# A change to a kernel

A Trainium2 kernel in raw Bass. Each change is traced through the code before it is run; then its result is given, and at the end why.

## The inputs

From the reference program:

~~~python
kernel_name = 'mk_decoder_postln_d2_seqx_r4_184c0b'
~~~

The reference program's inputs, by name, type and shape:

~~~text
x: float32 [1, 2048, 256]
ctx_768: float32 [1, 1601, 192]
L0_attn_conv_w: float32 [256, 1, 3, 3]
L0_attn_pe_w: float32 [256, 256]
L0_attn_qkv_w: float32 [768, 256]
L0_attn_out_w: float32 [256, 256]
L0_xattn_w_q: float32 [256, 1024]
L0_xattn_w_k: float32 [192, 1024]
L0_xattn_w_v: float32 [192, 1024]
L0_xattn_w_out: float32 [1024, 256]
L0_xattn_b_out: float32 [256]
L0_ffn_norm_weight: float32 [256]
L0_ffn_router_weight: float32 [16, 256]
L0_ffn_router_bias: float32 [16]
L0_ffn_fc1_weight: float32 [16, 1024, 256]
L0_ffn_fc1_bias: float32 [16, 1024]
L0_ffn_fc2_weight: float32 [16, 256, 1024]
L0_ffn_fc2_bias: float32 [16, 256]
L1_attn_wq: float32 [256, 2, 128]
L1_attn_wk: float32 [256, 2, 128]
L1_attn_wv: float32 [256, 2, 128]
L1_attn_wo: float32 [2, 128, 256]
L1_xattn_w_q: float32 [256, 256]
L1_xattn_b_q: float32 [256]
L1_xattn_w_k: float32 [192, 256]
L1_xattn_b_k: float32 [256]
L1_xattn_w_v: float32 [192, 256]
L1_xattn_b_v: float32 [256]
L1_xattn_w_o: float32 [256, 256]
L1_xattn_b_o: float32 [256]
L1_ffn_routing_token: float32 [256]
L1_ffn_gamma_light: float32 [256]
L1_ffn_w1_light: float32 [256, 128]
L1_ffn_b1_light: float32 [128]
L1_ffn_w2_light: float32 [128, 256]
L1_ffn_b2_light: float32 [256]
L1_ffn_gamma_heavy: float32 [256]
L1_ffn_w1_heavy: float32 [256, 1024]
L1_ffn_b1_heavy: float32 [1024]
L1_ffn_w2_heavy: float32 [1024, 256]
L1_ffn_b2_heavy: float32 [256]
~~~

## The kernel

This version passes the check below. Parts that the changes do not touch are left out, as marked.

~~~python
import concourse.bass as bass
import numpy as np
from concourse import mybir
from contextlib import ExitStack
F32 = mybir.dt.float32
BF16 = mybir.dt.bfloat16
F32R = mybir.dt.float32r
U32 = mybir.dt.uint32
ALU = mybir.AluOpType
ACT = mybir.ActivationFunctionType
AX = mybir.AxisListType
P = 128
T = 2048
D = 256
NT = T // P
# ... lines 16 to 19 left out
NC_ = (CTX + P - 1) // P
# ... lines 21 to 26 left out
        self.eng, self.sem, self.n = eng, sem, 0
# ... lines 28 to 40 left out
class Mem:
    def __init__(self, nc, ctx, sems):
        self.nc, self.ctx, self.sems = nc, ctx, sems
    def sb(self, name, shape, dt=F32):
        return self.ctx.enter_context(self.nc.sbuf_tensor(name, shape, dt))
    def ps(self, name, shape, dt=F32):
        return self.ctx.enter_context(self.nc.psum_tensor(name, shape, dt))
    def sem(self, name):
        self.sems.append(self.nc.alloc_semaphore(name=name))
        return self.sems[-1]
def l0_attention_heads(nc, A, G, sems):
    H, HD = 16, 16
    with ExitStack() as ctx:
# ... lines 54 to 60 left out
        with ExitStack() as c1:
            m1 = Mem(nc, c1, sems)
# ... lines 63 to 92 left out
            def rows_of(queue, x, cs, cols, sem):
                for c in cs:
                    mine = slice(16 * (c % 8), 16 * (c % 8) + 16)
                    if x == "q":
                        for a in range(2):
                            queue.dma_start(qT[64 * a:64 * a + HD, c, cols], qp[mine, c // 8, cols]).then_inc(sem, 16)
                    else:
                        a, spot = c % 8 // 4, 4 * (c // 8) + c % 4
                        queue.dma_start(kT[64 * a:64 * a + HD, spot, cols], kp[mine, c // 8, cols]).then_inc(sem, 16)
            first, rest = slice(0, 512), slice(512, T)
            with nc.Block() as block:
# ... lines 104 to 131 left out
                def _(dve):
                    def conv(n):
                        cols = slice(n * 512, (n + 1) * 512)
                        for j in range(DJ):
                            nc.vector.tensor_scalar(xc[:, j, cols], xp[:, j, n * 512:n * 512 + 512], cw[:, j, 0:1],
                                                    None, ALU.mult).then_inc(s_tap, 1)
# ... lines 138 to 144 left out
                    def embed(n):
                        dve.wait_ge(s_conv, 2 * n + 2)
                        for j in range(DJ):
                            dve.wait_ge(s_full, place["xs", n, j] + 1)
                            nc.vector.tensor_tensor(xs[:, j, n * 512:(n + 1) * 512], bank(("xs", n, j))[:, :],
                                                    xc[:, j, n * 512:(n + 1) * 512], ALU.add).then_inc(s_xs, 1)
# ... lines 151 to 209 left out
        with ExitStack() as c2:
            m2 = Mem(nc, c2, sems)
            NS = H * 16
            NU = 4
            rows = [m2.sb(f"rows{i}", [P, T], BF16) for i in range(NU)]
            prT = [m2.sb(f"prT{i}", [P, 16, P], BF16) for i in range(NU)]
            mx = [m2.sb(f"mx{i}", [P, 2], BF16) for i in range(NU)]
# ... lines 217 to 222 left out
            s_sc, s_rd, s_mx = m.sem("a_scores"), m.sem("a_rounded"), m.sem("a_max")
# ... lines 224 to 233 left out
            with nc.Block() as block:
# ... lines 235 to 288 left out
                def _(dve):
                    def rounded(n, u, half):
                        wait(dve, s_tp, 2 * (n - NU) + 2, n - NU)
                        dve.wait_ge(s_sc, 2 * n + half + 1)
                        nc.vector.tensor_scalar(rows[u][:, half * 1024:(half + 1) * 1024], pS[half][:, :],
                                                1.0, None, ALU.mult, ALU.max,
                                                accum_out=mx[u][:, half:half + 1]).then_inc(s_rd, 1)
                    def maximum(n, u):
                        dve.wait_ge(s_rd, 2 * n + 2)
                        nc.vector.tensor_tensor(mb[u][:, :], mx[u][:, 0:1], mx[u][:, 1:2], ALU.max).then_inc(s_mx, 1)
# ... lines 299 to 310 left out
                    def step(n, u):
                        first = isinstance(n, int) and n == 0
# ... lines 313 to 330 left out
                def _(pool):
                    def step(n, u):
                        pool.wait_ge(s_mx, n + 1)
                        pool.sem_inc(s_go, 1)
                        for half in range(2):
                            r = rows[u][:, half * 1024:(half + 1) * 1024]
                            nc.gpsimd.tensor_scalar(r, r, -1.0, mb[u][:, 0:1], ALU.mult, ALU.add).then_inc(s_df, 1)
# ... lines 338 to 351 left out
    G.ident = m.sb("ident", [P, P])
    G.ident_b = m.sb("ident_b", [P, P], BF16)
    G.ones = m.sb("ones", [P, P])
    G.ones_b = m.sb("ones_b", [P, P], BF16)
    G.scratch = m.sb("scratch", [P, 1])
def identities(nc, pool, G, s_set):
    nc.gpsimd.memset(G.ident[:, :], 0.0).then_inc(s_set, 1)
# ... lines 359 to 364 left out
    nc.gpsimd.tensor_copy(G.ident_b[:, :], G.ident[:, :]).then_inc(s_set, 1)
    pool.wait_ge(s_set, 5)
def l0_attention_out(nc, A, G, sems):
    with ExitStack() as ctx:
# ... lines 369 to 378 left out
        s_w, s_c, s_eps = m.sem("p0_w"), m.sem("p0_ctx"), m.sem("p0_eps")
# ... lines 380 to 383 left out
        with nc.Block() as block:
# ... lines 385 to 446 left out
            def _(act):
# ... lines 448 to 452 left out
                def deviation(c):
                    g = slice(4 * c, 4 * c + 4)
                    act.wait_ge(s_mv, 4 * c + 4)
                    nc.scalar.activation(sd[:, g], mv[:, g, 1], ACT.Sqrt, bias=eps[:, :]).then_inc(s_sd, 1)
# ... lines 457 to 467 left out
                act.wait_ge(s_eps, 1)
# ... lines 469 to 481 left out
            def _(dve):
                def statistics(c):
                    for b in range(2):
                        t = 4 * c + 2 * b
                        both = G.xN[:, t:t + 2, :]
                        dve.wait_ge(s_y, 2 * c + b + 1)
                        nc.vector.tensor_tensor(both, pY[b][:, :, :], both, ALU.add).then_inc(s_add, 1)
# ... lines 489 to 493 left out
                def normalised(c):
# ... lines 495 to 498 left out
                    for t in range(4 * c, 4 * c + 4):
                        nc.vector.tensor_scalar(G.xN[:, t, :], G.xN[:, t, :], mv[:, t, 0:1], rstd[:, t:t + 1],
                                                ALU.subtract, ALU.mult).then_inc(s_nm, 1)
                nc.vector.memset(eps[:, :], LN_EPS).then_inc(s_eps, 1)
# ... lines 503 to 515 left out
def l0_cross_heads(nc, A, G, sems):
# ... lines 517 to 524 left out
    NP = 4
# ... lines 526 to 531 left out
        before = done(g, kt - 1) if kt else done(g - 1, NK - 1)
# ... lines 533 to 549 left out
    first = [("k", 0, r) for r in range(4)] + [("q", 0), ("q", 1)]
# ... lines 551 to 562 left out
    with ExitStack() as ctx:
# ... lines 564 to 584 left out
        on = [m.sb(f"x0on{i}", [P, QG]) for i in range(2)]
# ... lines 586 to 611 left out
        with nc.Block() as block:
# ... lines 613 to 642 left out
            def _(pool):
# ... lines 644 to 652 left out
                for t in range(NT):
                    nc.gpsimd.tensor_tensor(G.xN[:, t, :], G.xN[:, t, :], bo[:, :], ALU.add).then_inc(s_res, 1)
# ... lines 655 to 776 left out
            def _(dve):
# ... lines 778 to 786 left out
                def maximum(name):
# ... lines 788 to 792 left out
                    if i % MX == MX - 1:
# ... lines 794 to 797 left out
                        nc.vector.tensor_reduce(nm[g % 2][:, :], hm[g % 2][:, :, :, :].rearrange("p a t n -> p (a t) n"),
                                                AX.X, ALU.min).then_inc(s_nm, 1)
# ... lines 800 to 811 left out
                def normalise(g):
# ... lines 813 to 816 left out
                    nc.vector.tensor_tensor(on[g % 2][:, :], oc[:, :], rc[:, :], ALU.mult).then_inc(s_on, 1)
# ... lines 818 to 826 left out
                def added(name):
# ... lines 828 to 834 left out
                    both = G.xN[:, t:t + 2, :].rearrange("p t d -> p (t d)")
# ... lines 836 to 912 left out
def l1_cross_heads(nc, A, G, sems):
# ... lines 914 to 926 left out
        before = done(u, kt - 1) if kt else done(u - 1, STEPS - 1)
# ... lines 928 to 949 left out
    first = [(x, 0, r) for x in ("k", "q") for r in range(4)] + [("v", t) for t in range(NC_)]
# ... lines 951 to 959 left out
    with ExitStack() as ctx:
# ... lines 961 to 965 left out
        bias = m.sb("x1bias", [P, 4])
# ... lines 967 to 990 left out
        s_rc, s_wo, s_bo, s_res, s_eps = (m.sem("x1" + k) for k in ("_recip", "_wo", "_bo", "_biasadded", "_epsset"))
# ... lines 992 to 1008 left out
        with nc.Block() as block:
            @block.sync
            def _(sp):
# ... lines 1012 to 1014 left out
                sp.dma_start(bias[:, :], A["x1_bqk"]).then_inc(s_in, 16)
# ... lines 1016 to 1020 left out
                def stack(j):
# ... lines 1022 to 1026 left out
                    for a in range(2):
                        mine = slice(32 * (j % 4) + 16 * a, 32 * (j % 4) + 16 * a + 16)
                        sp.dma_start(sq[j % 2][64 * a + 48:64 * a + 49, :].bitcast(F32), zero[:, :]).then_inc(s_stack[j % 2], 16)
                        for dst, parts in ((sk[j % 2], (kh, kl, kh)), (sq[j % 2], (qh, qh, ql))):
                            for i, part in enumerate(parts):
                                sp.dma_start(dst[64 * a + 16 * i:64 * a + 16 * i + 16, :].bitcast(F32),
                                             part[mine, :].bitcast(F32)).then_inc(s_stack[j % 2], 16)
# ... lines 1034 to 1043 left out
            def _(pool):
# ... lines 1045 to 1060 left out
                for t in range(NT):
                    nc.gpsimd.tensor_tensor(G.xN[:, t, :], G.xN[:, t, :], bo[:, :], ALU.add).then_inc(s_res, 1)
            @block.tensor
            def _(pe_):
# ... lines 1065 to 1154 left out
                for u in range(HALVES):
                    for kt in range(STEPS):
                        mine = units_in(u, kt)
# ... lines 1158 to 1169 left out
            def _(dve):
# ... lines 1171 to 1179 left out
                def maximum(name):
# ... lines 1181 to 1187 left out
                    if i % MX == MX - 1:
# ... lines 1189 to 1193 left out
                        nc.vector.tensor_reduce(nm[u % 2][:, :], hm[u % 2][:, :, :, :].rearrange("p a t n -> p (a t) n"),
                                                AX.X, ALU.min).then_inc(s_nm, 1)
# ... lines 1196 to 1225 left out
                def added(name):
# ... lines 1227 to 1233 left out
                    both = G.xN[:, t:t + 2, :].rearrange("p t d -> p (t d)")
# ... lines 1235 to 1241 left out
                def normalised(c):
# ... lines 1243 to 1246 left out
                    for t in range(4 * c, 4 * c + 4):
                        nc.vector.tensor_scalar(G.xN[:, t, :], G.xN[:, t, :], mv[:, t, 0:1], rstd[:, t:t + 1],
                                                ALU.subtract, ALU.mult).then_inc(s_nd, 1)
                nc.vector.memset(eps[:, :], LN_EPS).then_inc(s_eps, 1)
# ... lines 1251 to 1269 left out
            def _(act):
                def high(name):
# ... lines 1272 to 1278 left out
                    nc.scalar.activation((qh if x == "q" else kh)[:, c0:c1], bank(name)[:, 0:c1 - c0], ACT.Identity,
                                         bias=bias[:, b:b + 1]).then_inc(s_hi, 1)
# ... lines 1281 to 1307 left out
                def deviation(c):
                    g = slice(4 * c, 4 * c + 4)
                    act.wait_ge(s_mv, 4 * c + 4)
                    nc.scalar.activation(sd[:, g], mv[:, g, 1], ACT.Sqrt, bias=eps[:, :]).then_inc(s_sd, 1)
                act.wait_ge(s_eps, 1)
# ... lines 1313 to 1340 left out
def l1_self_attention(nc, A, G, sems, acc_d):
    H, HD = 2, 128
    NG = T // QG
    NX = NG * H
    NP = 4
# ... lines 1346 to 1373 left out
    first = project(0) + maxima(0) + project(1) + [("shift", 0)]
# ... lines 1375 to 1378 left out
    with ExitStack() as ctx:
# ... lines 1380 to 1411 left out
        s_rot, s_set, s_eps = [m.sem(f"a1_tables{c}") for c in range(NG)], m.sem("a1_masks"), m.sem("a1_epsset")
# ... lines 1413 to 1433 left out
        with nc.Block() as block:
# ... lines 1435 to 1459 left out
            def _(pool):
# ... lines 1461 to 1463 left out
                nc.gpsimd.affine_select(out=mq[:, :], in_=mq[:, :], compare_op=ALU.is_ge, fill=-BIG,
                                        base=0, pattern=[[-1, P]], channel_multiplier=1).then_inc(s_set, 1)
                nc.gpsimd.affine_select(out=mk[:, :], in_=mk[:, :], compare_op=ALU.is_ge, fill=-BIG,
                                        base=0, pattern=[[1, P]], channel_multiplier=-1).then_inc(s_set, 1)
                for n, (x, u) in enumerate(steps):
                    total, both = acc[x % 2], pr[n % NP]
                    done = sums_done(n)
                    pool.wait_ge(s_ex, n + 1)
                    if u == 0:
                        if x >= 2:
                            wait_filled(pool, ("sum", x - 2))
                        if x >= H:
                            nc.gpsimd.tensor_tensor(total[:, :], both[:, 0, :], both[:, 1, :], ALU.add)\
                                .then_inc(s_pa, 1)
                        else:
                            nc.gpsimd.tensor_copy(total[:, :], both[:, 0, :]).then_inc(s_pa, 1)
                    for a in range(2):
# ... lines 1481 to 1484 left out
                        nc.gpsimd.tensor_tensor(total[:, c:], total[:, c:], both[:, a, c:], ALU.add).then_inc(s_pa, 1)
            @block.tensor
            def _(pe_):
# ... lines 1488 to 1508 left out
                def maximum(name):
# ... lines 1510 to 1515 left out
                    else:
# ... lines 1517 to 1519 left out
                        here = slice(i * P, (i + 1) * P)
# ... lines 1521 to 1547 left out
                def transposes(name):
                    _, c, b = name
                    for i in range(2):
                        t = 4 * c + 2 * b + i
                        pe_.wait_ge(s_nd if name[0] == "x" else s_nd3, t + 1)
                        for j in range(DJ):
                            mm = nc.tensor.transpose(bank(name)[:, j * 2 * P + i * P:j * 2 * P + (i + 1) * P],
                                                     G.xN[:, t, j * P:(j + 1) * P], G.ident[:, :])
# ... lines 1556 to 1562 left out
                def scores(n):
# ... lines 1564 to 1570 left out
                    for a in range(2):
                        kt = 2 * u + a
                        c = min(column(x, kt), 2 * P)
                        keys, o = slice(kt * P, (kt + 1) * P), pST[n % 2][:, a, c:]
# ... lines 1575 to 1600 left out
                for name in first:
# ... lines 1602 to 1612 left out
            def _(dve):
                def low(kind, x):
                    g, h = x // H, x % H
                    here = slice(g * QG, (g + 1) * QG)
# ... lines 1617 to 1619 left out
                    nc.vector.tensor_tensor(dst, ta["qk".index(kind)][:, :], high.bitcast(F32), ALU.subtract)\
                        .then_inc(s_lo, 1)
                def straight(name):
# ... lines 1623 to 1625 left out
                    here = slice((x // H) * QG, (x // H + 1) * QG)
                    emptied(nc.vector.tensor_tensor(ta["qk".index(kind)][:, :], bank(name)[:, :], cos[:, here], ALU.mult),
# ... lines 1628 to 1630 left out
                def swapped(name):
                    kind, x = name[0][0], name[1]
                    wait_filled(dve, name)
                    here = slice((x // H) * QG, (x // H + 1) * QG)
                    emptied(nc.vector.tensor_tensor(tb[:, :], bank(name)[:, :], sin[:, here], ALU.mult), name)
                    wait_emptied(dve, (kind, x))
                    wait_emptied(dve, name)
                    mine = ta["qk".index(kind)][:, :]
                    nc.vector.tensor_tensor(mine, mine, tb[:, :], ALU.add).then_inc(s_add, 1)
                    if kind == "k":
                        low("k", x)
                def maximum(name):
# ... lines 1643 to 1646 left out
                    emptied(nc.vector.tensor_reduce(hm[:, i, p:p + 1], bank(name)[:, 0:width], AX.X, ALU.max,
                                                    negate=True), name)
                    if i == 3 and p == g:
                        for back in maxima(x)[-3:]:
                            wait_emptied(dve, back)
                        if x >= 2:
                            wait_filled(dve, ("shift", x - 2))
                        nc.vector.tensor_reduce(nm[x % 2][:, :], hm[:, :, 0:g + 1], AX.X, ALU.min).then_inc(s_nm, 1)
# ... lines 1655 to 1665 left out
                def out(name):
# ... lines 1667 to 1672 left out
                    for i in range(2):
                        t = 4 * (x // H) + 2 * b + i
                        ins = nc.vector.scalar_tensor_tensor(G.xN[:, t, :], bank(name)[:, i * D:(i + 1) * D],
                                                             rs[x % 2][:, 2 * b + i:2 * b + i + 1], G.xN[:, t, :],
                                                             ALU.mult, ALU.add)
# ... lines 1678 to 1684 left out
                def normalised(c):
                    g = slice(4 * c, 4 * c + 4)
# ... lines 1687 to 1689 left out
                    for t in range(4 * c, 4 * c + 4):
                        nc.vector.tensor_scalar(G.xN[:, t, :], G.xN[:, t, :], mv[:, t, 0:1], rstd[:, t:t + 1],
                                                ALU.subtract, ALU.mult).then_inc(s_nd, 1)
                def expert_rows(c):
                    g = slice(4 * c, 4 * c + 4)
# ... lines 1695 to 1697 left out
                    nc.vector.tensor_tensor(dn[:, g], fl[:, g], ex[:, g, D], ALU.add).then_inc(s_d3, 1)
# ... lines 1699 to 1701 left out
                    for t in range(4 * c, 4 * c + 4):
                        nc.vector.scalar_tensor_tensor(G.xN[:, t, :], ex[:, t, 0:D], rd[:, t:t + 1], G.xN[:, t, :],
                                                       ALU.mult, ALU.add).then_inc(s_r3, 1)
# ... lines 1705 to 1708 left out
                def expert_normalised(c):
                    g = slice(4 * c, 4 * c + 4)
# ... lines 1711 to 1713 left out
                    for t in range(4 * c, 4 * c + 4):
                        nc.vector.tensor_scalar(G.xN[:, t, :], G.xN[:, t, :], mv3[:, t, 0:1], rstd3[:, t:t + 1],
                                                ALU.subtract, ALU.mult).then_inc(s_nd3, 1)
# ... lines 1717 to 1720 left out
                nc.vector.memset(eps[:, :], LN_EPS).then_inc(s_eps, 1)
# ... lines 1722 to 1724 left out
                for name in first:
# ... lines 1726 to 1745 left out
            def _(act):
# ... lines 1747 to 1772 left out
                def expert_deviation(c):
                    g = slice(4 * c, 4 * c + 4)
                    act.wait_ge(s_mv3, 4 * c + 4)
                    nc.scalar.activation(sd3[:, g], mv3[:, g, 1], ACT.Sqrt, bias=eps[:, :]).then_inc(s_sd3, 1)
                def deviation(c):
                    g = slice(4 * c, 4 * c + 4)
                    act.wait_ge(s_mv, 4 * c + 4)
                    nc.scalar.activation(sd[:, g], mv[:, g, 1], ACT.Sqrt, bias=eps[:, :]).then_inc(s_sd, 1)
# ... lines 1781 to 1785 left out
                def exponentials(n):
# ... lines 1787 to 1792 left out
                    if u < 2 * g:
                        nc.scalar.activation(pr[n % NP][:, :, :], pST[n % 2][:, :, :], ACT.Exp, scale=1.0 / HD)\
                            .then_inc(s_ex, 1)
                        return
                    for a in range(2):
                        c = column(x, 2 * u + a)
                        ins = nc.scalar.activation(pr[n % NP][:, a, c:], pST[n % 2][:, a, c:], ACT.Exp, scale=1.0 / HD)
                    ins.then_inc(s_ex, 1)
                act.wait_ge(s_eps, 1)
                expert_deviation(0)
                for name in first[:2]:
                    unit(name)
                expert_deviation(1)
                for name in first[2:]:
# ... lines 1807 to 1821 left out
def l0_moe(nc, A, G, sems, rows_d, acc_d):
    E, CAP, F = 16, P, 1024
    FT = F // P
    W = D + E
    AW = D + 1
    SLOTS, ROWS, BIASES = 6, 4, 4
    with ExitStack() as ctx:
        m = Mem(nc, ctx, sems)
        ic = [m.sb(f"m_ic{e}", [P, 1], U32) for e in range(E)]
        w1 = [m.sb(f"m_w1{i}", [P, DJ, F]) for i in range(SLOTS)]
        w2 = [m.sb(f"m_w2{i}", [P, FT, D]) for i in range(SLOTS)]
        b1 = m.sb("m_b1", [P, E * FT])
# ... lines 1834 to 1840 left out
        def load_w2(sp, e):
            sp.dma_start(w2[e % SLOTS][:, :, :], A["moe_w2T"][e].rearrange("(g p) n -> p g n", p=P))\
                .then_inc(s_w2[e % SLOTS], 16)
        def load_b2(sp, e):
            sp.dma_start(b2[e % BIASES][:, :], A["moe_b2"][0, e * D:(e + 1) * D].partition_broadcast(P))\
                .then_inc(s_b2[e % BIASES], 16)
        with ExitStack() as c1:
            m1 = Mem(nc, c1, sems)
            xr = m1.sb("m_xr", [P, NT, W])
            xrT = G.xT
# ... lines 1851 to 1856 stand in the diff
            rms = m1.sb("m_rms", [P, NT])
# ... lines 1858 to 1867 stand in the diff
            su = m1.sb("m_su", [P, NT])
            ri = m1.sb("m_ri", [P, NT])
            zero = m1.sb("m_zero", [P, 4, AW])
            pX = [m1.ps(f"m_pX{i}", [P, 2 * P]) for i in range(2)]
            pL = [m1.ps(f"m_pL{i}", [E, 512]) for i in range(2)]
            pN = m1.ps("m_pN", [P, NT * E])
# ... lines 1874 to 1883 stand in the diff
                    sp.dma_start(nw[:, :], A["moe_nw"].partition_broadcast(P)).then_inc(s_in, 16)
                    sp.dma_start(rw[:, :, :], A["moe_rwT"].rearrange("(j p) n -> p j n", p=P)).then_inc(s_in, 16)
                    sp.dma_start(rb[:, :], A["moe_rb"]).then_inc(s_in, 16)
                    sp.dma_start(b1[:, :], A["moe_b1"]).then_inc(s_b1, 16)
                    sp.wait_ge(s_z, 1)
                    for q in range(4):
                        sp.dma_start(acc_d[512 * q:512 * q + 512, :].rearrange("(t p) n -> p t n", p=P),
                                     zero[:, :, :]).then_inc(s_out, 16)
                    for e in range(SLOTS):
                        load_w1(sp, e)
                        load_w2(sp, e)
                    for e in range(BIASES):
                        load_b2(sp, e)
                    sp.wait_ge(s_pr, NT)
                    sp.dma_start(rows_d.rearrange("(t p) n -> p t n", p=P), xr[:, :, :]).then_inc(s_out, 16)
# ... lines 1899 to 1904 stand in the diff
                    def deviation(c):
                        g = slice(4 * c, 4 * c + 4)
                        if c >= 2:
                            act.wait_ge(s_mv, 4 * c - 4)
                        nc.scalar.activation(sd[:, g], G.mv[:, g, 1], ACT.Sqrt, bias=eps[:, :]).then_inc(s_sd, 1)
                    def mean_square(c):
                        g = slice(4 * c, 4 * c + 4)
                        for t in range(4 * c, 4 * c + 4):
                            act.wait_ge(s_nm, t + 1)
                            if t >= 1:
# ... lines 1915 to 1918 left out
                        nc.scalar.activation(rms[:, g], ss[:, g], ACT.Sqrt, bias=eps[:, :], scale=1.0 / D)\
# ... lines 1920 to 1926 left out
                    act.wait_ge(s_eps, 1)
                    deviation(0)
                    deviation(1)
                    mean_square(0)
                    deviation(2)
                    mean_square(1)
                    copied(0)
                    deviation(3)
                    mean_square(2)
                    copied(1)
                    mean_square(3)
                    copied(2)
                    copied(3)
                    act.wait_ge(s_mx, 1)
                    for t in range(NT):
                        nc.scalar.activation(ln[:, t, :], pN[:, t * E:(t + 1) * E], ACT.Exp, bias=mx[:, t:t + 1],
                                             accum_out=su[:, t:t + 1]).then_inc(s_e, 1)
                    act.wait_ge(s_ri, 1)
                    for t in range(NT):
                        act.wait_ge(s_e, t + 1)
                        nc.scalar.activation(xr[:, t, D:W], ln[:, t, :], ACT.Copy, scale=ri[:, t:t + 1])\
                            .then_inc(s_pr, 1)
                @block.tensor
                def _(pe_):
                    pe_.wait_ge(s_in, 48)
                    def logits(n):
                        pe_.wait_ge(s_xc, 4 * n + 4)
                        if n >= 2:
                            pe_.wait_ge(s_lc, n - 1)
                        for j in range(DJ):
                            mm = nc.tensor.matmul(pL[n % 2][:, :], rw[:, j, :], xrT[:, j, n * 512:(n + 1) * 512],
                                                  start=(j == 0), stop=(j == DJ - 1))
                        mm.then_inc(s_l, 1)
                    for t in range(NT):
                        pe_.wait_ge(s_xr, t + 1)
                        if t >= 2:
                            pe_.wait_ge(s_xc, t - 1)
                        for j in range(DJ):
                            mm = nc.tensor.transpose(pX[t % 2][:, j * P:(j + 1) * P], xr[:, t, j * P:(j + 1) * P],
                                                     G.ident[:, :])
                        mm.then_inc(s_xt, 1)
                        if t >= 5 and t % 4 == 1:
                            logits(t // 4 - 1)
# ... lines 1970 to 1977 stand in the diff
                @block.vector
# ... lines 1979 to 1986 stand in the diff
                            dve.wait_ge(s_st, t - 7)
                            nc.vector.bn_aggr(G.mv[:, t, :], G.st[:, t, :]).then_inc(s_mv, 1)
                    def normalised(c):
                        g = slice(4 * c, 4 * c + 4)
                        dve.wait_ge(s_sd, c + 1)
                        nc.vector.reciprocal(rstd[:, g], sd[:, g]).then_inc(s_rs, 1)
                        dve.wait_ge(s_rs, c + 1)
                        for t in range(4 * c, 4 * c + 4):
                            nc.vector.tensor_scalar(G.xN[:, t, :], G.xN[:, t, :], G.mv[:, t, 0:1], rstd[:, t:t + 1],
                                                    ALU.subtract, ALU.mult).then_inc(s_nm, 1)
                    def scaled(c):
                        g = slice(4 * c, 4 * c + 4)
                        dve.wait_ge(s_rms, c + 1)
                        nc.vector.reciprocal(rr[:, g], rms[:, g]).then_inc(s_rr, 1)
                        dve.wait_ge(s_rr, c + 1)
                        for t in range(4 * c, 4 * c + 4):
                            nc.vector.scalar_tensor_tensor(xr[:, t, 0:D], G.xN[:, t, :], rr[:, t:t + 1], nw[:, :],
                                                           ALU.mult, ALU.mult).then_inc(s_xr, 1)
                    nc.vector.memset(eps[:, :], LN_EPS).then_inc(s_eps, 1)
                    normalised(0)
# ... lines 2007 to 2012 stand in the diff
                    scaled(1)
                    copied(0)
                    normalised(3)
                    scaled(2)
                    copied(1)
                    scaled(3)
                    copied(2)
                    copied(3)
                    dve.wait_ge(s_lc, 4)
                    seq = Seq(dve, s_c)
                    for r in range(CAP // 8):
                        cur = lt if r == 0 else work
                        eight = slice(8 * r, 8 * r + 8)
                        seq(nc.vector.max(top[:, eight], cur[:, :]))
                        seq(nc.vector.max_index(ti[:, eight], top[:, eight], cur[:, :]))
                        seq(nc.vector.match_replace(work[:, :], top[:, eight], cur[:, :], -3.0e38))
                        if r == 0:
                            dve.wait_ge(s_n, 1)
                            nc.vector.tensor_reduce(mx[:, :], pN[:, :].rearrange("p (t e) -> p t e", e=E), AX.X,
                                                    ALU.max, negate=True).then_inc(s_mx, 1)
# ... lines 2033 to 2039 stand in the diff
        with ExitStack() as c2:
            m2 = Mem(nc, c2, sems)
            xe = [m2.sb(f"m_xe{i}", [P, W]) for i in range(ROWS)]
            xeT = [m2.sb(f"m_xeT{i}", [P, DJ, P]) for i in range(2)]
            hT = [m2.sb(f"m_hT{i}", [P, FT, P]) for i in range(2)]
            yb = [m2.sb(f"m_yb{i}", [P, D]) for i in range(2)]
            ct = [m2.sb(f"m_ct{i}", [P, AW]) for i in range(2)]
            pX = [m2.ps(f"m_pG{i}", [P, 2 * P]) for i in range(2)]
            pH = [[m2.ps(f"m_pH{i}{h}", [P, 4, P]) for h in range(2)] for i in range(2)]
            pY = [m2.ps(f"m_pE{i}", [P, D]) for i in range(2)]
# ... lines 2050 to 2052 left out
            with nc.Block() as block:
                @block.sync
                def _(sp):
                    for e in range(SLOTS, E):
# ... lines 2057 to 2063 left out
                    for b in range(E - SLOTS + BIASES, E):
# ... lines 2065 to 2067 left out
                def _(pool):
# ... lines 2069 to 2074 left out
                    for e in range(E):
# ... lines 2076 to 2079 left out
                        nc.gpsimd.indirect_dma_start(
                            acc_d, bass.IndirectOffsetOnAxis(ic[e][:, 0:1], 0), ct[e % 2][:, :], None,
                            compute_op=ALU.add).then_inc(s_sc, 16)
                        if e + ROWS < E:
                            gather(e + ROWS)
                    pool.wait_ge(s_sc, 16 * E)
                @block.tensor
                def _(pe_):
                    def transposes(e):
# ... lines 2089 to 2091 left out
                        for j in range(DJ):
                            mm = nc.tensor.transpose(pX[e % 2][:, j * P:(j + 1) * P],
                                                     xe[e % ROWS][:, j * P:(j + 1) * P], G.ident[:, :])
# ... lines 2095 to 2119 left out
                    for e in range(E):
                        if e + 2 < E:
                            transposes(e + 2)
                        if e + 1 < E:
# ... lines 2124 to 2126 left out
                def _(act):
                    act.wait_ge(s_b1, 16)
                    for e in range(E):
                        if e >= 2:
                            act.wait_ge(s_y, e - 1)
                        for f in range(FT):
                            act.wait_ge(s_h, 2 * e + f // 4 + 1)
                            nc.scalar.activation(hT[e % 2][:, f, :], pH[e % 2][f // 4][:, f % 4, :], ACT.Gelu,
                                                 bias=b1[:, e * FT + f:e * FT + f + 1]).then_inc(s_g, 1)
                @block.vector
                def _(dve):
# ... lines 2138 to 2145 left out
                    for e in range(E):
                        if e + 2 < E:
# ... lines 2148 to 2155 left out
                        nc.vector.tensor_tensor(yb[e % 2][:, :], pY[e % 2][:, :], b2[e % BIASES][:, :], ALU.add)\
                            .then_inc(s_yb, 1)
                        dve.wait_ge(s_yb, e + 1)
                        nc.vector.tensor_scalar(ct[e % 2][:, 0:D], yb[e % 2][:, :], gate, None, ALU.mult)\
                            .then_inc(s_ct, 1)
def l1_ffn(nc, A, G, sems, z_d, out_d):
    LH, F, NSEL = 128, 1024, 256
    FT = F // P
# ... lines 2164 to 2167 left out
    BACK = EPS * 56 * float(np.log(2.0))
# ... lines 2169 to 2195 left out
    with ExitStack() as ctx:
# ... lines 2197 to 2203 left out
        base, back = m.sb("f_base", [P, 1]), m.sb("f_back", [P, 1])
# ... lines 2205 to 2226 left out
        pX = [m.ps(f"g_pX{i}", [P, 2 * P]) for i in range(2)]
        pH = [m.ps(f"g_pH{i}", [P, 512]) for i in range(2)]
        pY = [m.ps(f"g_pY{i}", [P, 2 * D]) for i in range(3)]
        pt = m.ps("g_pt", [P, 1])
        s_rt, s_gam, s_w1, s_b1, s_w2, s_b2 = (m.sem("f" + k) for k in ("_rt", "_gammas", "_w1", "_b1", "_w2", "_b2"))
        s_dot, s_mx, s_gm, s_tri, s_na, s_base, s_back, s_arg = (
# ... lines 2233 to 2239 left out
        s_x, s_st, s_mv, s_sd, s_rs, s_nm, s_eps, s_od = (
            m.sem("g" + k) for k in ("_x", "_st", "_mv", "_sd", "_rs", "_normed", "_eps", "_outdma"))
        with nc.Block() as block:
# ... lines 2243 to 2264 left out
            def _(pool):
# ... lines 2266 to 2270 left out
                pool.wait_ge(s_mx, 1)
# ... lines 2272 to 2275 left out
                for t in range(NT):
                    pool.wait_ge(s_xn, t + 1)
                    nc.gpsimd.tensor_tensor(G.xN[:, t, :], G.xN[:, t, :], b2[:, 0:D], ALU.add).then_inc(s_pre, 1)
                for t in range(NT):
                    pool.wait_ge(s_ev, t + 1)
                    nc.gpsimd.tensor_tensor(yb[:, t, D:2 * D], yb[:, t, D:2 * D], b2[:, D:2 * D], ALU.add)\
                        .then_inc(s_yh, 1)
                    pool.wait_ge(s_pre, t + 1)
                    nc.gpsimd.tensor_tensor(G.xN[:, t, :], G.xN[:, t, :], yb[:, t, 0:D], ALU.add).then_inc(s_yl, 1)
            @block.tensor
            def _(pe_):
                def transposes(t):
# ... lines 2288 to 2290 left out
                    for j in range(DJ):
                        mm = nc.tensor.transpose(pX[t % 2][:, j * P:(j + 1) * P], xn[:, t, j * P:(j + 1) * P],
                                                 G.ident[:, :])
# ... lines 2294 to 2316 left out
                for t in range(NT):
# ... lines 2318 to 2320 left out
                    tok = slice(t * P, (t + 1) * P)
# ... lines 2322 to 2327 left out
            def _(act):
# ... lines 2329 to 2344 left out
                def exponential(r):
# ... lines 2346 to 2348 left out
                    nc.scalar.activation(ex[:, :], arg[:, :], ACT.Exp, scale=INV).then_inc(s_exp, 1)
# ... lines 2350 to 2353 left out
                def gelu(i):
# ... lines 2355 to 2358 left out
                    nc.scalar.activation(h[:, f, n * 512:(n + 1) * 512], pH[i % 2][:, :], ACT.Gelu,
                                         bias=b1[:, f:f + 1]).then_inc(s_g, 1)
# ... lines 2361 to 2363 left out
                nc.scalar.activation(u[:, :], z[:, :], ACT.Exp).then_inc(s_fin, 1)
                def deviation(q):
                    act.wait_ge(s_mv, 4 * q + 4)
                    act.wait_ge(s_eps, 1)
                    nc.scalar.activation(sd[:, 4 * q:4 * q + 4], mv[:, 4 * q:4 * q + 4, 1], ACT.Sqrt,
                                         bias=eps[:, :]).then_inc(s_sd, 1)
# ... lines 2370 to 2375 left out
            def _(dve):
                chain = Seq(dve, s_c)
                nc.vector.memset(eps[:, :], LN_EPS).then_inc(s_eps, 1)
# ... lines 2379 to 2381 left out
                for t in range(NT):
                    if t >= 2:
                        dve.wait_ge(s_dot, t - 1)
                    nc.vector.tensor_tensor_reduce(out=pr[t % 2][:, :], in0=G.xN[:, t, :], in1=rt[:, :], scale=1.0,
                                                   scalar=0.0, op0=ALU.mult, op1=ALU.add,
                                                   accum_out=sx[:, t:t + 1]).then_inc(s_dot, 1)
                dve.wait_ge(s_dot, NT)
                nc.vector.tensor_reduce(sm[:, :], sx[:, 0:NT], AX.X, ALU.max).then_inc(s_mx, 1)
# ... lines 2390 to 2392 left out
                for t in range(NT):
                    nc.vector.tensor_scalar(xn[:, t, :], G.xN[:, t, :], ri[:, t:t + 1], float(D) ** 0.5,
                                            ALU.mult, ALU.mult).then_inc(s_xn, 1)
                def rebase(r):
                    if r == 0:
                        dve.wait_ge(s_gm, 1)
                    else:
                        dve.wait_ge(s_log, r)
                        nc.vector.tensor_scalar(sx[:, NT:NT + 1], lg[:, :], EPS, back[:, :], ALU.mult, ALU.add)\
# ... lines 2402 to 2405 left out
                    nc.vector.tensor_scalar(arg[:, :], sx[:, :], base[:, :], TOP, ALU.subtract, ALU.min)\
                        .then_inc(s_arg, 1)
                    nc.vector.tensor_scalar(back[:, :], base[:, :], BACK, None, ALU.add).then_inc(s_back, 1)
                    dve.wait_ge(s_back, r + 1)
                    dve.wait_ge(s_exp, r + 1)
                for i in range(ITERS):
# ... lines 2412 to 2417 left out
                    nc.vector.tensor_scalar(least[:, :], ex[:, 0:NT], bound, None, ALU.min, ALU.add,
                                            accum_out=part[:, :]).then_inc(s_part, 1)
                dve.wait_ge(s_log, len(SPANS))
                chain(nc.vector.tensor_scalar(sx[:, NT:NT + 1], lg[:, :], EPS, back[:, :], ALU.mult, ALU.add))
                chain(nc.vector.tensor_scalar(z[:, :], sx[:, 0:NT], sx[:, NT:NT + 1], 0.0, ALU.subtract, ALU.min))
                chain(nc.vector.tensor_scalar(z[:, :], z[:, :], INV, None, ALU.mult))
                chain(nc.vector.tensor_scalar(ok[:, :], z[:, :], FLUSH, None, ALU.is_ge))
                chain(nc.vector.tensor_scalar(z[:, :], z[:, :], FLUSH - 100.0, None, ALU.max))
                chain(nc.vector.tensor_tensor(zr[:, :], z[:, :], ok[:, :], ALU.mult))
                chain(nc.vector.tensor_scalar(v[:, :], ok[:, :], 1000.0, -1000.0, ALU.mult, ALU.add))
                nc.vector.tensor_tensor(zr[:, :], zr[:, :], v[:, :], ALU.add).then_inc(s_z, 1)
# ... lines 2429 to 2432 left out
                for t in range(NT):
                    if t:
                        chain(nc.vector.tensor_scalar(junk[:, 0:t * P], bc[:, 0:t * P], zr[:, t:t + 1], None,
                                                      ALU.is_ge, ALU.add, accum_out=cnt[:, 0, t:t + 1]))
                    chain(nc.vector.tensor_scalar(junk[:, t * P:T], bc[:, t * P:T], zr[:, t:t + 1], None,
                                                  ALU.is_gt, ALU.add, accum_out=cnt[:, 1, t:t + 1]))
                    chain(nc.vector.scalar_tensor_tensor(junk[:, 0:P], bc[:, t * P:(t + 1) * P], zr[:, t:t + 1],
                                                         tri[:, :], ALU.is_equal, ALU.mult,
                                                         accum_out=cnt[:, 2, t:t + 1]))
                chain(nc.vector.tensor_tensor(cnt[:, 0, :], cnt[:, 0, :], cnt[:, 1, :], ALU.add))
# ... lines 2443 to 2449 left out
                def gather(t):
                    dve.wait_ge(s_yh, t + 1)
                    dve.wait_ge(s_yl, t + 1)
                    nc.vector.scalar_tensor_tensor(G.xN[:, t, :], yb[:, t, D:2 * D], coef[:, t:t + 1],
                                                   G.xN[:, t, :], ALU.mult, ALU.add).then_inc(s_x, 1)
# ... lines 2455 to 2460 left out
                def normalise(q):
# ... lines 2462 to 2464 left out
                    for t in range(4 * q, 4 * q + 4):
                        nc.vector.tensor_scalar(G.xN[:, t, :], G.xN[:, t, :], mv[:, t, 0:1], rstd[:, t:t + 1],
                                                ALU.subtract, ALU.mult).then_inc(s_nm, 1)
# ... lines 2468 to 2475 left out
    G = Shared()
# ... lines 2477 to 2483 left out
        G.o_nat = m.sb("o_nat", [P, NT, D], BF16)
        G.xN = m.sb("g_xN", [P, NT, D])
        G.s_x = m.sem("p0_x")
        l0_attention_heads(nc, A, G, sems)
        G.xT = m.sb("g_xT", [P, DJ, T])
        G.st, G.mv = m.sb("g_lnst", [P, NT, 6]), m.sb("g_lnmv", [P, NT, 2])
# ... lines 2490 to 2553 left out
~~~

## The check

Each version is built for the chip and then run in the instruction-level simulator with its race detector on. The run must end, and the outputs must be finite and agree with the reference within bounds. A version can fail by a data race, a semaphore race, a deadlock, NaN or inf, wrong values, a read of memory that it has not written, or a refusal by the build. The simulator fills memory that was never written with NaN and refuses most reads of bytes that still belong to an earlier tile.

## Change 1, to the kernel above

~~~diff
--- before.py
+++ after.py
@@ -1851,6 +1851,8 @@
             nw = m1.sb("m_nw", [P, D])
             rw = m1.sb("m_rw", [P, DJ, E])
             rb = m1.sb("m_rb", [E, 1])
+            both = slice(0, 2 * E + E)
+            first, second = slice(0, E), slice(2 * E, 3 * E)
             eps = m1.sb("m_eps", [P, 1])
             sq = m1.sb("m_sq", [P, D])
             ss = m1.sb("m_ss", [P, NT])
@@ -1858,10 +1860,12 @@
             sd = m1.sb("m_sd", [P, NT])
             rstd = m1.sb("m_rstd", [P, NT])
             rr = m1.sb("m_rr", [P, NT])
-            lt = m1.sb("m_lt", [E, T])
-            work = m1.sb("m_work", [E, T])
-            top = m1.sb("m_top", [E, CAP])
-            ti = m1.sb("m_ti", [E, CAP], U32)
+            lt = m1.sb("m_lt", [3 * E, T // 2])
+            work = m1.sb("m_work", [3 * E, T // 2])
+            top = m1.sb("m_top", [3 * E, CAP])
+            ti = m1.sb("m_ti", [3 * E, CAP], U32)
+            back = m1.sb("m_back", [E, 2, CAP])
+            keep = m1.sb("m_keep", [E, CAP])
             tf = m1.sb("m_tf", [E, CAP])
             ln = m1.sb("m_ln", [P, NT, E])
             mx = m1.sb("m_mx", [P, NT])
@@ -1874,10 +1878,10 @@
             pI = m1.ps("m_pI", [P, E])
             s_st, s_mv, s_sd, s_rs, s_nm = (m.sem("m" + k) for k in ("_stats", "_meanvar", "_dev", "_devinv", "_normed"))
             (s_in, s_sq, s_rms, s_rr, s_c, s_xr, s_xt, s_xc, s_l, s_lc, s_n, s_z, s_tf, s_it, s_ix, s_mx, s_e, s_ri,
-             s_pr, s_out, s_eps) = (m.sem("m" + k) for k in (
+             s_pr, s_out, s_eps, s_gap) = (m.sem("m" + k) for k in (
                  "_in", "_sq", "_rms", "_rmsinv", "_chain", "_xr", "_xrT", "_xrTcopied", "_logits", "_logcopied",
                  "_nat", "_zero", "_topf", "_idxT", "_idx", "_negmax", "_exp", "_suminv", "_gates", "_rows",
-                 "_epsset"))
+                 "_epsset", "_gapset"))
             with nc.Block() as block:
                 @block.sync
                 def _(sp):
@@ -1899,6 +1903,7 @@
                     sp.wait_ge(s_out, 80)
                 @block.gpsimd
                 def _(pool):
+                    nc.gpsimd.memset(lt[:, :], 0.0).then_inc(s_gap, 1)
                     nc.gpsimd.memset(zero[:, :, :], 0.0).then_inc(s_z, 1)
                 @block.scalar
                 def _(act):
@@ -1970,8 +1975,8 @@
                     logits(3)
                     pe_.wait_ge(s_lc, 4)
                     for t in range(NT):
-                        mm = nc.tensor.transpose(pN[:, t * E:(t + 1) * E], lt[:, t * P:(t + 1) * P],
-                                                 G.ident[0:E, 0:E])
+                        mine, c = second if t >= NT // 2 else first, t % (NT // 2) * P
+                        mm = nc.tensor.transpose(pN[:, t * E:(t + 1) * E], lt[mine, c:c + P], G.ident[mine, mine])
                     mm.then_inc(s_n, 1)
                     pe_.wait_ge(s_tf, 1)
                     nc.tensor.transpose(pI[:, :], tf[:, :], G.ident[0:E, 0:E]).then_inc(s_it, 1)
@@ -1979,8 +1984,8 @@
                 def _(dve):
                     def copied(n):
                         dve.wait_ge(s_l, n + 1)
-                        nc.vector.tensor_scalar(lt[:, n * 512:(n + 1) * 512], pL[n % 2][:, :], rb[:, :], None,
-                                                ALU.add).then_inc(s_lc, 1)
+                        nc.vector.tensor_scalar(lt[second if n >= 2 else first, n % 2 * 512:(n % 2 + 1) * 512],
+                                                pL[n % 2][:, :], rb[:, :], None, ALU.add).then_inc(s_lc, 1)
                     def statistics(c):
                         for t in range(4 * c, 4 * c + 4):
                             nc.vector.bn_stats(G.st[:, t, :], G.xN[:, t, :]).then_inc(s_st, 1)
@@ -2007,6 +2012,7 @@
                     statistics(2)
                     normalised(1)
                     dve.wait_ge(s_in, 48)
+                    dve.wait_ge(s_gap, 1)
                     scaled(0)
                     statistics(3)
                     normalised(2)
@@ -2033,7 +2039,13 @@
                         elif r == 4:
                             dve.wait_ge(s_e, NT)
                             nc.vector.reciprocal(ri[:, :], su[:, :]).then_inc(s_ri, 1)
-                    nc.vector.tensor_copy(tf[:, :], ti[:, :]).then_inc(s_tf, 1)
+                    seq(nc.vector.tensor_copy(back[:, 0, :], top[second, ::-1]))
+                    seq(nc.vector.tensor_scalar(back[:, 1, :], ti[second, ::-1], float(T // 2), None, ALU.add))
+                    seq(nc.vector.tensor_copy(tf[:, :], ti[first, :]))
+                    seq(nc.vector.tensor_tensor(keep[:, :], top[first, :], back[:, 0, :], ALU.is_ge))
+                    seq(nc.vector.tensor_tensor(tf[:, :], tf[:, :], back[:, 1, :], ALU.subtract))
+                    seq(nc.vector.tensor_tensor(tf[:, :], tf[:, :], keep[:, :], ALU.mult))
+                    nc.vector.tensor_tensor(tf[:, :], tf[:, :], back[:, 1, :], ALU.add).then_inc(s_tf, 1)
                     dve.wait_ge(s_it, 1)
                     for e in range(E):
                         nc.vector.tensor_copy(ic[e][:, :], pI[:, e:e + 1]).then_inc(s_ix, 1)
~~~

### Trace

1. The hunks in diff order:
   - 1851: names `both` (0:48), `first` (0:16) and `second` (32:48).
   - 1858: `lt` and `work` become `[48, 1024]`, `top` and `ti` become `[48, CAP]`; `back` `[16, 2, CAP]` and `keep` `[16, CAP]` are new.
   - 1874: new semaphore `s_gap`, added to both the names and the strings.
   - 1899: Pool memset of `lt`, incrementing `s_gap`.
   - 1970: transposes into `pN` read `lt[mine, c:c + P]` with `G.ident[mine, mine]`.
   - 1979: `copied(n)` writes half the columns of `lt[first]` or `lt[second]`.
   - 2007: DVE waits `s_gap` ≥ 1.
   - 2033: seven merge instructions replace one copy into `tf`.

2. Names and space. With E=16, 2*E + E = 48, so the slices are 0:16 and 32:48. `both` is not used in the printed lines of this function. `first` and `second` are local to `l0_moe`; its printed lines have no other use of them. CAP = P = 128. Per partition, `lt` and `work` fall from 8192 to 4096 bytes each, while `back` adds 1024 and `keep` 512, so the total shrinks. The tuple gains one name and one string, at the same final position.

3. Writers of `lt`. Does Pool's zero fill race with `copied`? Pool: `nc.gpsimd.memset(lt[:, :], 0.0).then_inc(s_gap, 1)`. DVE: `dve.wait_ge(s_gap, 1)` stands before `scaled(0)`, and DVE's first `copied(0)` comes after `scaled(1)`. The increment belongs to the memset itself and nothing else printed raises `s_gap`, so the wait is met only after the memset completes. The `zero` memset starts later on Pool, but `s_z` is still signalled by its own instruction. Closed.

4. `copied`, by hand. n=0: `lt[0:16, 0:512]` from `pL[0]`. n=1: `lt[0:16, 512:1024]` from `pL[1]`. n=2: `lt[32:48, 0:512]` from `pL[0]`. n=3: `lt[32:48, 512:1024]`. All 2048 tokens land once. The input `pL` and the scalar `rb` start at partition 0, while the output starts at 32. The Trainium skill's Vector engine page ties the hang condition to two SBUF tensor inputs in different quadrants; here there is one PSUM tensor and one pointer scalar, so that condition is absent. The differing output quadrant at most holds the instruction. The `s_lc` increments remain four, and both consumers wait for 4.

5. Transposes. t=0: `first`, c=0. t=7: `first`, c=896. t=8: `second`, c=0. t=15: `second`, c=896. Operands are `[16, 128]` and a `[16, 16]` identity block; for `second`, `G.ident[32:48, 32:48]` is again a diagonal block of the 128×128 identity, on the same partitions as the data. Start 32 is a legal row position. Output is `[128, 16]` in `pN`, columns t*16 to t*16+16. Values are therefore those of the old code.

6. A suspicion here: t=0..7 use row tile 0 and t=8..15 use row tile 32, all writing the same bank `pN`, with no wait between t=7 and t=8. The Trainium skill's PSUM page says that different row tiles may not access one PSUM bank at the same time and that software must keep them apart; overlap is a chip error. Within the instruction stream they sit on one engine, and matmuls are stated to complete in program order, so there is no unordered address overlap: the columns are disjoint, and the last transpose's `s_n` increment follows the others. Whether the check's conflict detection covers two writes from one engine in adjacent row tiles is not settled by the printed lines. This remains an exposed risk, with no wait that closes it.

7. `has_written` state: transposes write disjoint columns and nothing accumulates across them, so flag clearing across the bank does not change data. `pN` is first read by the `tensor_reduce` behind `dve.wait_ge(s_n, 1)`. Closed.

8. Top-k loop. r=0 reads `lt[:, :]` over 48 partitions; rows 16 to 31 hold zeros from Pool, rows 0:16 and 32:48 hold logits, so no unwritten byte is read. `match_replace` writes all of `work`. r=1..15 use `work`. Each half supplies 128 of 1024 values, and the final round r=15 fills columns 120:128 of `top` and `ti`. The zero rows give indices that nobody reads later. The -3.0e38 marker stays below any real logit.

9. Does the merge yield the same set? With a sorted descending and b reversed, position i compares a[i] with b[127-i]. Taking the larger at every i gives exactly the best 128 of the 256. For i=0 the comparison is a[0] with b[127]; for i=127 it is a[127] with b[0]. `ALU.is_ge` gives a tie to the lower token numbers. Order within an expert changes, but the indices both gather the rows and scatter-add the results, with each index unique, so the sum is unaffected.

10. Merge arithmetic. `back[:, 1, :]` = index + 1024 in fp32, at most 2047; `tf` = (a - b)*keep + b; all integers are far below 2^24, hence exact. `keep` is 0 or 1. Later `tf` is transposed through `G.ident` and cast into `ic`, as before.

11. Operand legality. `top[second, ::-1]` and `ti[second, ::-1]` read partitions 32:48 with step -1. The skill's VectorE pages list step ±1 as valid in their mode conditions, so the engine takes a backward step. The builder's handling of a negative slice is not printed. `back`, `keep` and `tf` start at partition 0. The `tensor_tensor` inputs `top[first]`, `back`, `tf` and `keep` all start in quadrant 0, so no two-quadrant pair arises. The uint32 input converts to fp32, as the old copy did.

12. Ordering of the chain. Each merge instruction but the last goes through `seq`. The body of `Seq` is left out, but the loop depends on it for `top` to `max_index` and on to `match_replace`. The final add increments `s_tf`, and PE waits `s_tf` ≥ 1. `s_tf` still receives one increment. In-place updates of `tf` name identical ranges for input and output. Closed by those increments.

13. Weighing. Data flow, counts and merge arithmetic hold. The riskiest new accesses are the transposes from partitions 32:48 into the shared bank, ordered by program order on PE, and the reversed slices. Neither is shown to fail in the check. The forecast is a pass, with some weight on a bank conflict or a build refusal.

Verdict before the run: it passes the check (chance of passing: 66 in 100).

### Result

The version failed with a data race.

~~~text
PsumBankConflict: PSUM bank conflict (core 0): PE WRITE(m_pN) and the earlier PE WRITE(m_pN) both use PSUM bank 4, partitions 0-31, and nothing orders them: the earlier instruction is PE instruction #15028 and engine PE is only synchronized with PE instructions through #15020. PSUM collision: two Tensor Engine matmuls from different row tiles (stationary operands at SBUF partitions 0 and 32, tiling mode 32x128) write the same PSUM bank quadrant (partitions 0-127 and 0-127) without ordering. The PE array runs different row tiles of one tiling mode concurrently; on trn2 this is NRT error 1004 (PSUM_COLLISION) at 4 or more fp32 columns per matmul and silently wrong sums at 1-2 columns.
Prior Instruction I-27392 :  PE Matmult out=[dt.float32@m_pN_set+112:[[256, 128], [1, 16]]] in=[dt.float32@ident_set:[[128, 16], [1, 16]], dt.float32@m_lt_set+896:[[1024, 16], [1, 128]]] start_tensor_calc=True stop_tensor_calc=True is_transpose=True tile_size=(32, 128) tile_position=(0, 0) 
Current Instruction I-27393 :  PE Matmult out=[dt.float32@m_pN_set+128:[[256, 128], [1, 16]]] in=[dt.float32@ident_set+4128:[[128, 16], [1, 16]], dt.float32@m_lt_set+32768:[[1024, 16], [1, 128]]] start_tensor_calc=True stop_tensor_calc=True is_transpose=True tile_size=(32, 128) tile_position=(32, 0) 
~~~

## Trying a fix

Step 6 found this: PE #15028 is t=7, row tile 0, and I-27393 is t=8, row tile 32, both in `pN`'s bank 4. A completion wait at that switch would be a repair; `s_n` can supply it, provided DVE then waits for 2.

~~~diff
--- before.py
+++ after.py
@@ -1976,4 +1976,7 @@
                     pe_.wait_ge(s_lc, 4)
                     for t in range(NT):
+                        if t == NT // 2:
+                            mm.then_inc(s_n, 1)
+                            pe_.wait_ge(s_n, 1)
                         mine, c = second if t >= NT // 2 else first, t % (NT // 2) * P
                         mm = nc.tensor.transpose(pN[:, t * E:(t + 1) * E], lt[mine, c:c + P], G.ident[mine, mine])
@@ -2034,5 +2037,5 @@
                         seq(nc.vector.match_replace(work[:, :], top[:, eight], cur[:, :], -3.0e38))
                         if r == 0:
-                            dve.wait_ge(s_n, 1)
+                            dve.wait_ge(s_n, 2)
                             nc.vector.tensor_reduce(mx[:, :], pN[:, :].rearrange("p (t e) -> p t e", e=E), AX.X,
                                                     ALU.max, negate=True).then_inc(s_mx, 1)
~~~

At t=8, `mm` is still the transpose of t=7, so PE stops until row tile 0 has finished with the bank. The second increment is issued after that wait, and DVE's 2 counts both. The later `pI` transpose, back on row tile 0, is ordered through `s_tf`. A left-out reader of `s_n`, or a fault in the merge that the run had not reached, remains possible. Chance of passing: 87 in 100.

The patched version passed the check.

The run confirms that one completion wait between t=7 and t=8 ends the conflict, and that the merge behind it runs clean; the patched version was not run on a chip. The patch cures the fault with the one wait that the row-tile switch needs. The second hunk, DVE's wait for 2, was not tested alone. The halved top-k and its merge stay.

## Why change 1 failed

The rule that decides comes from the message and the Trainium skill's PSUM page: different row tiles may not write one bank at the same time, and software must order them; the conflict goes by bank and quadrant, whatever the columns. Before the change every transpose into `pN` read `lt` from partition 0, so one row tile was used.

A run on a chip would be at risk too: the skill page reports error 1004 measured for such writes at 4 or more fp32 columns. This kernel on a chip was not run.

The trace in hindsight. Step 6 found the exact place and gave the PSUM page's warning, then set it against "matmuls are stated to complete in program order, so there is no unordered address overlap: the columns are disjoint". Disjoint columns and ordered completion do not make the writes safe: the rule does not go by address, and completing in order does not stop two row tiles from writing concurrently. Step 6 then left the matter as not settled. Step 13 repeated the error by calling the transposes into the shared bank "ordered by program order on PE", and forecast a pass.

The printed `pN` shape (256 fp32 per partition, half a bank), the slices 0:16 and 32:48, and the absence of a wait inside the loop already decided it.

Step 11's reversed slices and the merge of steps 9 and 10 stand unchanged in the patched version, which passed, so under this check they were sound.

To carry over. When a change moves matmul or transpose operands with few rows to another 32-partition start, check that no two row tiles of one tiling mode write the same quadrant of one PSUM bank without a wait on the earlier write's completion or an explicit drain between them. A bank of its own for each row tile also serves; issue order on PE and disjoint columns do not suffice.
